# A change to a kernel

A Trainium2 kernel in raw Bass. Each change is traced through the code before it is run; then its result is given, and at the end why.

## The inputs

The reference program's inputs, by name, type and shape:

~~~text
L0_attn_x: float32 [8, 256, 128]
L0_attn_Wq: float32 [128, 1024]
L0_attn_Wk: float32 [128, 1024]
L0_attn_Wv: float32 [128, 1024]
L0_attn_Wo: float32 [1024, 128]
L0_attn_W_feat: float32 [64, 128]
L0_ffn_expert_sel: float32 [32, 128]
L0_ffn_keys: float32 [32, 128, 64]
L0_ffn_values: float32 [32, 64, 128]
L1_attn_ln0_w: float32 [128]
L1_attn_ln0_b: float32 [128]
L1_attn_ln1_w: float32 [4, 128]
L1_attn_ln1_b: float32 [4, 128]
L1_attn_ln2_w: float32 [4, 128]
L1_attn_ln2_b: float32 [4, 128]
L1_attn_time_decay: float32 [4, 128]
L1_attn_time_first: float32 [4, 128]
L1_attn_tmk: float32 [4, 128]
L1_attn_tmv: float32 [4, 128]
L1_attn_tmr: float32 [4, 128]
L1_attn_Wk: float32 [4, 128, 128]
L1_attn_Wv: float32 [4, 128, 128]
L1_attn_Wr: float32 [4, 128, 128]
L1_attn_Wo: float32 [4, 128, 128]
L1_attn_cmk: float32 [4, 128]
L1_attn_cmr: float32 [4, 128]
L1_attn_Wck: float32 [4, 512, 128]
L1_attn_Wcv: float32 [4, 128, 512]
L1_attn_Wcr: float32 [4, 128, 128]
L1_ffn_gate_w: float32 [16, 128]
L1_ffn_w_gate: float32 [16, 128, 64]
L1_ffn_w_up: float32 [16, 128, 64]
L1_ffn_w_down: float32 [16, 64, 128]
L1_ffn_sw_gate: float32 [128, 64]
L1_ffn_sw_up: float32 [128, 64]
L1_ffn_sw_down: float32 [64, 128]
~~~

## The kernel

This version passes the check below. Parts that the changes do not touch are left out, as marked.

~~~python
from contextlib import ExitStack
import concourse.bass as bass
from concourse import mybir
F32 = mybir.dt.float32
BF16 = mybir.dt.bfloat16
ALU = mybir.AluOpType
ACT = mybir.ActivationFunctionType
AX = mybir.AxisListType
P = 128
B, T = 8, 256
N = B * T
G = 512
NG = N // G
# ... lines 14 to 19 left out
E1, K1 = 16, 8
C1 = E1 // 2 + 1
# ... lines 22 to 33 left out
PER_GROUP = [
# ... lines 35 to 39 left out
    (C1, ["g_done", "u_done", "silu_done", "su_done", "h1_done", "down1_done"]),
    (C1 - 1, ["cbc_done"]),
# ... lines 42 to 48 left out
SEMS = [
    "masks_in", "x_in_1", "x_in_2", "x_in_3", "x_in_4", "wqkv_in", "wfeat_in", "wo_in", "const_in", "sel0_in", "keys_in", "vals_in", "wrwkv_in", "vec_in",
    "rgate_in", "wgu_in", "wdn_in", "esel_in", "sel1_in",
    "ln_centered", "ln_squared", "ln_var", "ln_logged", "ln_rstd", "ln_normed",
    "const_ready", "sel_ready", "ones_ready",
# ... lines 54 to 69 left out
def two_blocks(nc, ins, out):
    with ExitStack() as ctx:
        def sb(name, shape, dt=F32):
            return ctx.enter_context(nc.sbuf_tensor(name, shape, dt))
        S = {name: ctx.enter_context(nc.semaphore(name)) for name in SEMS}
        bank = [ctx.enter_context(nc.psum_tensor(f"bank{i}", [P, G], F32)) for i in range(8)]
        x = sb("x", [P, N])
        nrm = sb("nrm", [P, N])
# ... lines 78 to 85 left out
        big = sb("big", [P, 4096 + 2 * C1 * P + C1 * P])
# ... lines 87 to 90 left out
        rgate = sb("rgate", [P, E1])
        wgu = big[:, 4096:4096 + 2 * C1 * P].rearrange("p (s e) -> p s e", s=2)
        wdn = big[:, 4096 + 2 * C1 * P:4096 + 2 * C1 * P + C1 * P].rearrange("p (c d) -> p c d", c=C1)
        sel = sb("sel", [3 * E0, C0 * P], BF16)
# ... lines 95 to 98 left out
        stack = sb("stack", [P, 2, 2, G])
# ... lines 100 to 124 left out
        minus_half = sb("minus_half", [P, E1])
# ... lines 126 to 135 left out
        def group(buf, g):
            return buf[:, (g - 1) * G:g * G] if isinstance(g, int) else buf[:, bass.ds((g - 1) * G, G)]
# ... lines 138 to 140 left out
        def _(sp):
            sp.dma_start(consts[:, 0:2 * P], dram["consts"][:, 0:2 * P]).then_inc(S["const_in"], 16)
            for g in range(1, NG + 1):
                sp.dma_start(group(x, g), dram["x"][:, (g - 1) * G:g * G]).then_inc(S[f"x_in_{g}"], 16)
# ... lines 145 to 160 left out
            sp.wait_ge(S["sel_ready"], 1)
            sp.dma_start(self32[0:3 * E1, 0:(C1 - 1) * P], dram["sel1"]).then_inc(S["sel1_in"], 16)
            with sp.Fori(1, NG + 1) as g:
# ... lines 164 to 167 left out
        h1 = stack[:, :, :, :].rearrange("p a b c -> p (a b c)")[:, 0:SEQ * T1].rearrange("p (s t) -> p s t", s=SEQ)
        h2 = stack[:, :, :, :].rearrange("p a b c -> p (a b c)")[:, 1024:1024 + SEQ * T1].rearrange("p (s t) -> p s t", s=SEQ)
# ... lines 170 to 221 left out
        SIDE1 = (xk, xv, xr, hn1)
# ... lines 223 to 230 left out
        def norm_moe1(j):
            return 4 * NG + j
        @block.tensor
        def _(pe):
# ... lines 235 to 241 left out
            def logits(n, E, b):
                static, sq, w = (SIDE0[2], None, esel) if E == E0 else (SIDE1[2], tokens_sq, rgate)
                cols = E0 if E == E0 else E1 + 1
                fixed(pe)
                pe.wait_ge(S["rng_ready"], n + 1)
                if E == E1:
                    pe.wait_ge(S["sq_ready"], n - NG + 1)
                for t in range(NT):
                    mm = pe.matmul(bank[b][:, t * cols:t * cols + E], static[:, t * P:(t + 1) * P], w[:, :],
                                   start=True, stop=True)
                    if E == E1:
# ... lines 253 to 263 left out
            for g in range(1, NG + 1):
                pe.wait_ge(S[f"x_in_{g}"], 16)
                center_group(g, group(x, g), g - 1)
# ... lines 267 to 287 left out
            def attend_group(g, first, final):
# ... lines 289 to 297 left out
                def features(p, s, h):
# ... lines 299 to 302 left out
                    pe.matmul(bank[FEAT[f % 2]][:, :], wfeat[:, h, :], stack[:, s, h, :], start=True,
# ... lines 304 to 341 left out
                for p in range(NP + 2):
                    a, c, d = p < NP, 1 <= p <= NP, p >= 2
                    side = not first
                    if a:
                        proj(p, 0)
                    if side and p == 0:
                        pe.wait_ge(S["x1_added"], j + 1)
                        center_group(norm_moe0(j), group(x, j), OUT)
                    if c:
                        score(p - 1, 0)
                    if p == NP and not final:
                        values(g + 1, 0)
                    if p == NP + 1 and not final:
# ... lines 355 to 361 left out
                    if p == NP and not final:
                        values(g + 1, 1)
                    if p == NP + 1 and not final:
# ... lines 365 to 374 left out
                    if p == NP and not final:
# ... lines 376 to 381 left out
                    if p == NP and not final:
# ... lines 383 to 395 left out
                    if p == NP + 1 and not final:
# ... lines 397 to 402 left out
            with pe.Fori(1, NG - 1) as j:
# ... lines 404 to 407 left out
            pe.wait_ge(S["sel_ready"], 1)
            SIDE = 7
            def experts0(g, first):
                pe.wait_ge(S["gt_copied"], g + 1)
                def up(c):
                    pe.wait_ge(S["relu_done"], 16 * g + max(c - 1, 0))
                    pe.matmul(bank[2 + c % 2][:, :], keys[:, c * P:(c + 1) * P], group(nrm, g),
                              start=True, stop=True).then_inc(S["up_done"], 1)
                    pe.wait_ge(S["h_done"], 16 * g + max(c - 1, 0))
                    pe.matmul(bank[4 + c % 2][:, :], sel[:, c * P:(c + 1) * P], group(gt, g),
# ... lines 418 to 424 left out
                for c in range(C0 + 2):
# ... lines 426 to 429 left out
                    if first:
                        if c == 1:
                            pe.wait_ge(S["x1_added"], NG + 1)
                            center_group(norm_moe0(NG), group(x, NG), SIDE)
# ... lines 434 to 439 left out
                    else:
                        j = g - 1
                        if c == 1:
                            pe.wait_ge(S["x2_added"], j + 1)
                            pe.wait_ge(S["gt_copied"], NG + 1)
                            center_group(norm_pre(j), group(x, j), SIDE)
# ... lines 446 to 453 left out
            with pe.Fori(1, NG) as j:
# ... lines 455 to 516 left out
            def center_moe1(j):
# ... lines 518 to 520 left out
                center_group(norm_moe1(j), group(x, j), TAIL[j - 1])
            def variance_moe1(j):
                variance_group(norm_moe1(j), SIDE1[0], TAIL[j - 1])
            for s in range(STEPS):
# ... lines 525 to 535 left out
                if s == 0:
                    pe.wait_ge(S["x2_added"], NG + 1)
                    center_group(norm_pre(NG), group(x, NG), SIDE)
# ... lines 539 to 542 left out
                if s == ITEMS:
                    pe.wait_ge(S["gw_sq"], 1)
                    pe.wait_ge(S["normed1"], ITEMS)
                    pe.matmul(bank[CEN1][:, 0:E1], ones, msk[:, 0, 0:E1], start=True,
                              stop=True).then_inc(S["gw_ss"], 1)
                    pe.wait_ge(S["rgate_in"], 16)
                if s == LAST + 6:
                    pe.wait_ge(S["normed2"], ITEMS)
                    logits(NG + 1, E1, CEN2)
# ... lines 552 to 562 left out
                if s == LAST + 8:
                    turn_gates(NG + 1, E1, CEN2)
            pe.wait_ge(S["wgu_in"], 16)
            pe.wait_ge(S["wdn_in"], 16)
            pe.wait_ge(S["sel_ready"], 2)
            def experts1(g, first, final):
                pe.wait_ge(S["gt_copied"], NG + g + 1)
                def up1(c):
                    m = P
                    fixed(pe)
                    pe.wait_ge(S["silu_done"], C1 * g + max(c - 1, 0))
                    pe.matmul(bank[0 + c % 2][0:m, :], wgu[:, 0, c * P:c * P + m], group(nrm, g),
                              start=True, stop=True).then_inc(S["g_done"], 1)
                    fixed(pe)
                    pe.wait_ge(S["su_done"], C1 * g + max(c - 1, 0))
                    pe.matmul(bank[2 + c % 2][0:m, :], wgu[:, 1, c * P:c * P + m], group(nrm, g),
                              start=True, stop=True).then_inc(S["u_done"], 1)
                    if c < C1 - 1:
                        fixed(pe)
                        pe.wait_ge(S["h1_done"], C1 * g + max(c - 1, 0))
                        pe.matmul(bank[4 + c % 2][:, :], sel[0:3 * E1, c * P:(c + 1) * P],
                                  group(gt[0:3 * E1, :], g), start=True, stop=True).then_inc(S["cbc_done"], 1)
                def down1(c):
                    m = P
                    if c == 0:
                        pe.wait_ge(S["y_added"], g)
                    pe.wait_ge(S["h1_done"], C1 * g + c + 1)
                    pe.matmul(bank[6][:, :], wdn[0:m, c, :], hh[0:m, c % 3, :], start=(c == 0),
                              stop=(c == C1 - 1)).then_inc(S["down1_done"], 1)
                for c in range(C1 + 2):
                    if c < C1:
                        up1(c)
                    if c >= 2:
                        down1(c - 2)
                    if first and c == 0:
                        pe.wait_ge(S["x3_added"], NG)
                        pe.wait_ge(S["ck_relu"], FC * ITEMS)
                        center_group(norm_moe1(NG), group(x, NG), SIDE)
                    if first and c == 1:
                        variance_group(norm_moe1(NG), SIDE1[0], SIDE)
                    if not final and c == 3:
                        pe.wait_ge(S["gt_copied"], NG + g + 1)
                        pe.wait_ge(S["ln_normed"], 5 * NG)
                        logits(NG + g + 1, E1, SIDE)
                    if not final and c == 8:
                        turn_gates(NG + g + 1, E1, SIDE)
            experts1(1, True, False)
            with pe.Fori(2, NG) as g:
                experts1(g, False, False)
            experts1(NG, False, True)
        @block.scalar
        def _(act):
# ... lines 615 to 632 left out
            def gate_exp(n, E, by_tanh=False):
                if E == E1:
# ... lines 635 to 641 left out
            def square_tokens(n):
                act.wait_ge(S["rng_ready"], n + 1)
                act.wait_ge(S["logit_done"], n)
                act.activation(tokens_sq, SIDE1[2], ACT.Square).then_inc(S["sq_ready"], 1)
# ... lines 646 to 656 left out
            def attend_group(g, side):
                def squares(p, s):
                    act.wait_ge(S["proj_done"], 16 * g + 2 * p + s + 1)
                    act.wait_ge(S["feat_done"], 32 * g + (4 * (p - 1) + 2 * s + 2 if p else 0))
                    act.activation(stack[0:64, s, 0, :], bank[PROJ[s]][0:64, :], ACT.Identity)
                    act.activation(stack[64:128, s, 0, :], bank[PROJ[s]][0:64, :],
# ... lines 663 to 682 left out
            with act.Fori(1, NG - 1) as j:
# ... lines 684 to 686 left out
            def ln0_affine(j):
                act.wait_ge(S["ln_normed"], norm_ln0(j))
                act.activation(group(rs, j), twice, ACT.Identity, bias=Ccol(2),
                               scale=Ccol(1)).then_inc(S["ln0_affined"], 1)
            def experts0(g, first):
                for c in range(C0):
# ... lines 693 to 695 left out
                    if first:
# ... lines 697 to 714 left out
            with act.Fori(1, NG) as j:
# ... lines 716 to 811 left out
            def square_moe1(j):
                square_group(norm_moe1(j), SIDE1, TAIL[j - 1])
            def log_moe1(j):
                log_group(norm_moe1(j), SIDE1, TAIL[j - 1])
            def exp_moe1(j):
                exp_group(norm_moe1(j), SIDE1)
            for s in range(STEPS):
# ... lines 819 to 851 left out
                if s == LAST + 6:
                    gate_exp(NG + 1, E1)
# ... lines 854 to 865 left out
            square_group(norm_moe1(NG), SIDE1, SIDE)
            rstd_group(norm_moe1(NG), SIDE1, SIDE)
            def experts1(g, final):
                for c in range(C1):
                    m = P
                    act.wait_ge(S["g_done"], C1 * g + c + 1)
                    act.wait_ge(S["su_done"], C1 * g + max(c - 1, 0))
                    act.activation(hr[0:m, c % 2, :], bank[0 + c % 2][0:m, :], ACT.Silu).then_inc(S["silu_done"], 1)
                    if not final and c == 1:
                        square_tokens(NG + g + 1)
                    if not final and c == 5:
                        gate_exp(NG + g + 1, E1, by_tanh=True)
            with act.Fori(1, NG) as g:
                experts1(g, False)
            experts1(NG, True)
        @block.gpsimd
        def _(pool):
# ... lines 883 to 885 left out
            def attention_input(g):
                pool.wait_ge(S["ln_normed"], g if isinstance(g, int) else NG)
                pool.wait_ge(S["proj_done"], 16 * g)
                pool.tensor_copy(ng[:, :], group(nrm, g)).then_inc(S["ng_ready"], 1)
            def routing_input(n, i, dst, g):
                pool.wait_ge(S["ln_normed"], i)
                pool.wait_ge(S["logit_done"], n)
                if dst is SIDE1[2]:
                    pool.wait_ge(S["sq_ready"], n - NG)
                pool.tensor_copy(dst, group(nrm, g)).then_inc(S["rng_ready"], 1)
            def inverse_norms(j):
                pool.wait_ge(S["ss_guard"], j + 1)
                pool.wait_ge(S["logit_scaled"], 2 * j)
                pool.tensor_tensor(gsr[:, :], gsum[:, :], ones_half(NT), ALU.pow).then_inc(S["ss_inv"], 1)
            attention_input(1)
            pool.wait_ge(S["sel0_in"], 16)
            pool.tensor_copy(sel[:, :], self32[:, :]).then_inc(S["sel_ready"], 1)
            attention_input(2)
            with pool.Fori(1, NG - 1) as j:
                routing_input(j, norm_moe0(j), SIDE0[2], j)
                attention_input(j + 2)
            routing_input(NG - 1, norm_moe0(NG - 1), SIDE0[2], NG - 1)
            routing_input(NG, norm_moe0(NG), SIDE0[2], NG)
            pool.wait_ge(S["x2_added"], NG + 1)
            pool.memset(h1[:, :, 0:1], 0.0)
            pool.memset(h2[:, :, 0:1], 0.0)
            for i in range(2):
                pool.memset(kp[i].rearrange("p (s t) -> p s t", s=SEQ)[:, :, 0:1], FAR)
            pool.memset(e3b[:, :], 0.0)
            pool.memset(e4b[:, :], 0.0)
            pool.memset(kvb[:, :], 0.0)
            pool.memset(reset[:, :], 0.0).then_inc(S["ones_ready"], 1)
            pool.wait_ge(S["ones_ready"], 1)
            pool.memset(reset[:, :].rearrange("p (s t) -> p s t", s=SEQ)[:, :, 0:1], FAR).then_inc(S["ones_ready"], 1)
            def key_below_max(n):
                pool.wait_ge(S["p_scanned"], n + 1)
                pool.wait_ge(S["k_copied"], n + 1)
                if n >= 1:
                    pool.wait_ge(S["e4_done"], n)
                pool.tensor_tensor(seqs(a2), cur(kp[n % 2]), cur(pm), ALU.subtract).then_inc(S["a2_done"], 1)
            def weigh_value(n):
                pool.wait_ge(S["e4_done"], n + 1)
                pool.wait_ge(S["v_copied"], n + 1)
                if n >= 1:
                    pool.wait_ge(S["aa_scanned"], n)
                pool.tensor_tensor(cur(kvb[:, :]), cur(e4b[:, :]), seqs(vs[n % 2]), ALU.mult).then_inc(S["kv_done"], 1)
            def own_value(n):
                pool.wait_ge(S["e2_done"], n + 1)
                pool.wait_ge(S["v_copied"], n + 1)
                pool.tensor_tensor(t2, e2, vs[n % 2], ALU.mult).then_inc(S["t2_done"], 1)
            def state_den(n):
                pool.wait_ge(S["e1_done"], n + 1)
                pool.wait_ge(S["bb_scanned"], n + 1)
                pool.tensor_tensor(seqs(t3), seqs(e1), prev(bb[:, :]), ALU.mult).then_inc(S["t3_done"], 1)
            def denominator(n):
                pool.wait_ge(S["e2_done"], n + 1)
                pool.wait_ge(S["t3_done"], n + 1)
                if n >= 1:
                    pool.wait_ge(S["den2_done"], n)
                pool.tensor_tensor(dn, e2, t3, ALU.add).then_inc(S["den_done"], 1)
            def state_num(n):
                pool.wait_ge(S["e1_done"], n + 1)
                pool.wait_ge(S["aa_scanned"], n + 1)
                pool.tensor_tensor(seqs(t1), seqs(e1), prev(aa[:, :]), ALU.mult).then_inc(S["t1_done"], 1)
            def numerator(n):
                pool.wait_ge(S["t1_done"], n + 1)
                pool.wait_ge(S["t2_done"], n + 1)
                if n >= 1:
                    pool.wait_ge(S["rw_done"], n)
                pool.tensor_tensor(num, t1, t2, ALU.add).then_inc(S["num_done"], 1)
            def shift2(n):
                pool.wait_ge(S["affined2"], n + 1)
                if n >= 1:
                    pool.wait_ge(S["mixed2"], 2 * n)
                pool.tensor_tensor(seqs(dif2), h2[:, :, 1:T1], h2[:, :, 0:T], ALU.subtract).then_inc(S["diff2"], 1)
            def add_ffn(n):
                g = n % NG + 1
                pool.wait_ge(S["kv_gated"], n + 1)
                pool.wait_ge(S["centered2"], n + 1)
                pool.tensor_tensor(group(rs, g), kvg, group(rs, g), ALU.add).then_inc(S["x_out"], 1)
            for s in range(STEPS):
                do(key_below_max, s)
# ... lines 968 to 973 stand in the diff
                if s == LAST + 5:
                    pool.wait_ge(S["gw_guard"], 1)
                    pool.tensor_tensor(gn[:, 3, 0:E1], gn[:, 2, 0:E1], ones_half(E1), ALU.pow).then_inc(S["gw_inv"], 1)
                    inverse_norms(1)
                do(state_num, s)
# ... lines 979 to 986 stand in the diff
        @block.vector
        def _(dve):
            def norm_group(i, side, dst):
                dve.wait_ge(S["ln_rstd"], i)
                dve.tensor_tensor(dst, side[1], side[3], ALU.mult).then_inc(S["ln_normed"], 1)
            dve.memset(minus_half[:, :], -0.5)
            dve.memset(lg[:, :, :], UNUSED)
            dve.memset(top2[:, :, :], UNUSED)
            dve.memset(v_aug[:, :, :, HD:HD + 1], 1.0).then_inc(S["const_ready"], 1)
            dve.wait_ge(S["const_ready"], 1)
            def guard_norms(j, b):
                raw = bank[b][:, 0:NT * (E1 + 1)].rearrange("p (t e) -> p t e", t=NT)
                dve.wait_ge(S["logit_done"], NG + j + 1)
                dve.tensor_scalar(gsum[:, :], raw[:, :, E1], NORM_EPS2, None, ALU.max).then_inc(S["ss_guard"], 1)
            def copy_logits(j, E, K, b):
                base = 0 if E == E0 else NG
                n = base + j + 1
                dve.wait_ge(S["logit_done"], n)
                dve.wait_ge(S["gate_exp"], base + j)
                if E == E0:
                    dve.tensor_copy(lg[:, :, 0:E], bank[b][:, 0:NT * E].rearrange("p (t e) -> p t e", t=NT)
                                    ).then_inc(S["logit_copied"], 1)
                    dve.wait_ge(S["logit_copied"], n)
                    dve.tensor_scalar(gn[:, :, 0:E], lg[:, :, 0:E], SIG_MIN, None,
                                      ALU.max).then_inc(S["logit_bounded"], 1)
                else:
                    raw = bank[b][:, 0:NT * (E + 1)].rearrange("p (t e) -> p t e", t=NT)
                    dve.wait_ge(S["ss_inv"], j + 1)
                    dve.tensor_tensor(lg[:, :, 0:E], raw[:, :, 0:E],
                                      gsr[:, :].unsqueeze(2).to_broadcast([P, NT, E]),
                                      ALU.mult).then_inc(S["logit_scaled"], 1)
                    dve.wait_ge(S["logit_scaled"], 2 * j + 1)
                    dve.tensor_tensor(lg[:, :, 0:E], lg[:, :, 0:E],
                                      gn[:, 3, 0:E].unsqueeze(1).to_broadcast([P, NT, E]),
                                      ALU.mult).then_inc(S["logit_scaled"], 1)
                    dve.wait_ge(S["logit_scaled"], 2 * j + 2)
                    dve.sem_inc(S["logit_copied"], 1)
                    fixed(dve)
                    dve.wait_ge(S["logit_copied"], n)
                for t in range(NT):
                    last = dve.max(top[:, t, :], lg[:, t, 0:E])
                last.then_inc(S["top_found"], 1)
            def choose(j, E, K):
                n = (0 if E == E0 else NG) + j + 1
                if K < 8:
                    dve.wait_ge(S["top_found"], n)
                    dve.tensor_copy(top2[:, :, 0:K], top[:, :, 0:K]).then_inc(S["top_packed"], 1)
                    fixed(dve)
                    dve.wait_ge(S["top_packed"], n)
                else:
                    fixed(dve)
                    dve.wait_ge(S["top_found"], n)
                for t in range(NT):
                    if K < 8:
                        last = dve.match_replace(repl[:, t, :], top2[:, t, :], lg[:, t, :], TAKEN)
                    else:
                        last = dve.match_replace(repl[:, t, 0:E], top[:, t, :], lg[:, t, 0:E], TAKEN)
                last.then_inc(S["top_replaced"], 1)
                dve.wait_ge(S["top_replaced"], n)
                dve.tensor_scalar(msk[:, :, 0:E], repl[:, :, 0:E], TAKEN, None,
                                  ALU.is_equal).then_inc(S["gate_mask"], 1)
            def weigh(j, E, by_tanh=False):
                n = (0 if E == E0 else NG) + j + 1
                dve.wait_ge(S["gate_exp"], n)
                if by_tanh:
                    dve.tensor_scalar(gs[:, :, 0:E], ex[:, :, 0:E], 0.5, None, ALU.mult).then_inc(S["gate_sum"], 1)
                    dve.wait_ge(S["gate_sum"], n)
                    dve.tensor_scalar(gr[:, :, 0:E], gs[:, :, 0:E], 0.5, None, ALU.add).then_inc(S["gate_recip"], 1)
                else:
                    dve.tensor_scalar(gs[:, :, 0:E], ex[:, :, 0:E], 1.0, None, ALU.add).then_inc(S["gate_sum"], 1)
                    dve.wait_ge(S["gate_sum"], n)
                    dve.reciprocal(gr[:, :, 0:E], gs[:, :, 0:E]).then_inc(S["gate_recip"], 1)
                dve.wait_ge(S["gate_recip"], n)
                dve.wait_ge(S["gate_mask"], n)
                dve.tensor_tensor(gm[:, :, 0:E], gr[:, :, 0:E], msk[:, :, 0:E], ALU.mult).then_inc(S["gate_masked"], 1)
                dve.wait_ge(S["gate_masked"], n)
                if E == E1:
                    dve.tensor_reduce(gsum[:, :], gm[:, :, 0:E], AX.X, ALU.add).then_inc(S["gate_norm"], 1)
                    dve.wait_ge(S["gate_norm"], 3 * j + 1)
                    dve.reciprocal(den[:, 0, :], gsum[:, :]).then_inc(S["gate_norm"], 1)
                    dve.wait_ge(S["gate_norm"], 3 * j + 2)
                    dve.tensor_tensor(gr[:, :, 0:E], gm[:, :, 0:E],
                                      den[:, 0, :].unsqueeze(2).to_broadcast([P, NT, E]),
                                      ALU.mult).then_inc(S["gate_norm"], 1)
                    dve.wait_ge(S["gate_norm"], 3 * j + 3)
            def split(j, E):
                base = 0 if E == E0 else NG
                n = base + j + 1
                gates = gm if E == E0 else gr
                dve.wait_ge(S["gt_done"], base + j)
                hi, mid, lo = (parts[:, :, i * E:(i + 1) * E] for i in range(3))
                dve.tensor_copy(hi, gates[:, :, 0:E]).then_inc(S["part_hi"], 1)
                dve.wait_ge(S["part_hi"], n)
                dve.tensor_tensor(r1[:, :, 0:E], gates[:, :, 0:E], hi, ALU.subtract).then_inc(S["part_r1"], 1)
                dve.wait_ge(S["part_r1"], n)
                dve.tensor_copy(mid, r1[:, :, 0:E]).then_inc(S["part_mid"], 1)
                dve.wait_ge(S["part_mid"], n)
                dve.tensor_tensor(lo, r1[:, :, 0:E], mid, ALU.subtract).then_inc(S["parts_ready"], 1)
            def copy_gates(j, E, b):
                n = (0 if E == E0 else NG) + j + 1
                dve.wait_ge(S["gt_done"], n)
                dve.tensor_copy(group(gt[0:3 * E, :], j),
                                bank[b][0:3 * E, :].bitcast(BF16)[:, 0:G]).then_inc(S["gt_copied"], 1)
            for g in range(1, NG + 1):
                dve.wait_ge(S["ln_rstd"], g)
                dve.tensor_tensor(group(nrm, g), bank[g - 1][:, :], lnr[:, g - 1, :], ALU.mult).then_inc(S["ln_normed"], 1)
            PROJ, SC, AV, YT, OUT = (0, 1), 4, 5, 6, 7
            def values(g, k):
                dve.wait_ge(S["av_done"], 16 * g - (8 if k < NT else 0))
                dve.wait_ge(S["v_done"], 8 * g + k + 1)
                t, half, hv = k % NT, k // NT, H // 2
# ... lines 1098 to 1108 stand in the diff
                    dve.wait_ge(S["score_done"], 32 * g + 4 * p + i + 1)
                    dve.wait_ge(S["av_done"], 16 * g + (2 * (p - 1) + i // 2 + 1 if p else 0))
                    dve.tensor_tensor(scores[:, i, :], bank[SC][:, 0:3 * P], causal, ALU.mult).then_inc(S["masked"], 1)
                def normalise(p, b):
                    n = 2 * p + b
                    av = bank[AV][:, 0:4 * (HD + 1)].rearrange("p (h j e) -> p h j e", h=2, j=2)
                    dve.wait_ge(S["av_done"], 16 * g + n + 1)
                    dve.tensor_scalar(den[:, b, :], av[:, :, :, HD], DEN_EPS, None, ALU.add).then_inc(S["den_ready"], 1)
                    dve.wait_ge(S["den_ready"], 32 * g + 2 * n + 1)
                    dve.reciprocal(rden[:, b, :], den[:, b, :]).then_inc(S["den_ready"], 1)
                    dve.wait_ge(S["den_ready"], 32 * g + 2 * n + 2)
                    dve.wait_ge(S["yt_done"], 8 * g + p)
                    for h in range(2):
                        ins_ = dve.tensor_tensor(ynorm[:, 2 * b:2 * b + 2, h, :], av[:, h, :, 0:HD],
                                                 rden[:, b, 2 * h:2 * h + 2].unsqueeze(2).to_broadcast([P, 2, HD]),
                                                 ALU.mult)
                    ins_.then_inc(S["ynormed"], 1)
                def copy_yt(p):
                    dve.wait_ge(S["yt_done"], 8 * g + p + 1)
                    dve.wait_ge(S["wo_done"], 8 * g + p)
                    dve.tensor_copy(yt[:, :], bank[YT][:, :]).then_inc(S["yt_copied"], 1)
                j = g - 1
                for p in range(NP + 2):
                    a, c, d = p < NP, 1 <= p <= NP, p >= 2
                    side, ahead = not first, not final
                    if c:
                        mask(p - 1, 0)
                    if p == NP and ahead:
                        values(g + 1, 0)
                    if p == NP + 1 and ahead:
                        values(g + 1, 4)
# ... lines 1140 to 1148 stand in the diff
                        values(g + 1, 5)
# ... lines 1150 to 1156 stand in the diff
                        mask(p - 1, 2)
                    if side and p == 1:
                        copy_logits(j, E0, K0, OUT)
                    if p == NP and ahead:
                        values(g + 1, 2)
                    if c:
                        normalise(p - 1, 0)
                    if side and p == 2:
                        copy_gates(j, E0, OUT)
                    if side and p == 1:
                        choose(j, E0, K0)
                    if c:
                        mask(p - 1, 3)
                    if p == NP and ahead:
                        values(g + 1, 3)
                    if c:
                        normalise(p - 1, 1)
                    if side and p == 1:
                        weigh(j, E0)
                        split(j, E0)
                dve.wait_ge(S["wo_done"], 8 * g + 8)
                xg = group(x, g)
                dve.tensor_tensor(xg, bank[OUT][:, :], xg, ALU.add).then_inc(S["x1_added"], 1)
            for k in range(2 * NT):
                values(1, k)
            dve.wait_ge(S["masks_in"], 16)
            dve.tensor_copy(identb[:, :], ident).then_inc(S["const_ready"], 1)
            attend_group(1, True, False)
            with dve.Fori(1, NG - 1) as j:
                attend_group(j + 1, False, False)
            attend_group(NG, False, True)
            SIDE = 7
            def experts0(g, first):
                for c in range(C0):
                    dve.wait_ge(S["relu_done"], 16 * g + c + 1)
                    dve.wait_ge(S["gbc_done"], 16 * g + c + 1)
                    dve.wait_ge(S["down_done"], 16 * g + max(c - 2, 0))
                    dve.tensor_tensor(hh[:, c % 3, :], bank[4 + c % 2][:, :], hr[:, c % 2, :],
                                      ALU.mult).then_inc(S["h_done"], 1)
                    if first:
                        if c == 4:
                            norm_group(norm_moe0(NG), SIDE0, group(nrm, NG))
                        if c == 6:
                            copy_logits(NG, E0, K0, SIDE)
                        if c == 8:
                            choose(NG, E0, K0)
                        if c == 9:
                            weigh(NG, E0)
                        if c == 10:
                            split(NG, E0)
                        if c == 12:
                            copy_gates(NG, E0, SIDE)
                    else:
                        if c == 4:
                            norm_group(norm_pre(g - 1), SIDE0, SIDE0[2])
                        if c == 9:
                            norm_group(norm_ln0(g - 1), SIDE0, twice)
                dve.wait_ge(S["down_done"], 16 * g + C0)
                xg = group(x, g)
                dve.tensor_tensor(xg, bank[6][:, :], xg, ALU.add).then_inc(S["x2_added"], 1)
            experts0(1, True)
            with dve.Fori(1, NG) as j:
                experts0(j + 1, False)
            dve.wait_ge(S["decay_exp"], L)
            dve.wait_ge(S["ones_ready"], 2)
            dve.tensor_scalar(negdec[:, :], expdec[:, :], -1.0, None, ALU.mult).then_inc(S["decay_neg"], 1)
            dve.wait_ge(S["decay_neg"], 1)
            def norm1(n):
                dve.wait_ge(S["rstd1"], n + 1)
                if n >= 1:
                    dve.wait_ge(S["affined1"], n)
                dve.tensor_tensor(hn1, bank[0][:, :], rs1, ALU.mult).then_inc(S["normed1"], 1)
            def affine1(n):
                l = n // NG
                dve.wait_ge(S["normed1"], n + 1)
                dve.tensor_scalar(h1[:, :, 1:T1], seqs(hn1), vec[:, l, LNW:LNW + 1], vec[:, l, LNB:LNB + 1],
# ... lines 1233 to 1301 left out
            def add_output(n):
# ... lines 1303 to 1305 left out
                dve.tensor_tensor(group(rs, g), bank[3][:, :], group(rs, g), ALU.add).then_inc(S["x_mid"], 1)
# ... lines 1307 to 1314 left out
            def mix2(n, i):
                l = n // NG
                dve.wait_ge(S["diff2"], n + 1)
                if n >= 1:
                    if i == 0:
                        dve.wait_ge(S["ck_done"], 4 * n)
                    else:
                        dve.wait_ge(S["cr_done"], n)
                dve.scalar_tensor_tensor(out=seqs((xck, xcr)[i]), in0=seqs(dif2), scalar=vec[:, l, CMK + i:CMK + i + 1],
                                         in1=h2[:, :, 0:T], op0=ALU.mult, op1=ALU.add).then_inc(S["mixed2"], 1)
            def bound_cr(n):
                dve.wait_ge(S["cr_done"], n + 1)
                if n >= 1:
                    dve.wait_ge(S["cr_sig"], n)
                dve.tensor_scalar(ecr, bank[4][:, :], SIG_MIN, None, ALU.max).then_inc(S["cr_bounded"], 1)
            def gate_ffn(n):
                dve.wait_ge(S["cr_sig"], n + 1)
                dve.wait_ge(S["cv_done"], n + 1)
                if n >= 1:
                    dve.wait_ge(S["x_out"], n)
                dve.tensor_tensor(kvg, bank[5][:, :], scr, ALU.mult).then_inc(S["kv_gated"], 1)
            def norm_group_moe1(j):
                norm_group(norm_moe1(j), SIDE1, group(nrm, j))
            def add_rwkv(n):
                g = n - LAST + 1
                dve.wait_ge(S["x_out"], n + 1)
                dve.tensor_tensor(group(x, g), group(x, g), group(rs, g), ALU.add).then_inc(S["x3_added"], 1)
            for s in range(STEPS):
                finish(norm_group_moe1, s - 6)
                do(shift1, s - 1)
                do(mix1, s - 1, 0)
                do(norm2, s - 3)
                do(affine2, s - 3)
                do(receive_den, s - 2)
                do(mix1, s - 1, 1)
                if s == LAST + 7:
                    weigh(1, E1)
                do(mix2, s - 3, 0)
                if s == LAST + 7:
                    split(1, E1)
                do(mix1, s - 1, 2)
                do(gate_ffn, s - 4)
                do(running_max, s - 1)
                do(receive, s - 2)
                do(own_minus_past, s - 1)
                do(past_below_max, s - 1)
                do(own_below, s - 1)
                do(add_output, s - 2)
                if s == LAST + 6:
                    guard_norms(1, 1)
                if s == 1:
                    norm_group(norm_pre(NG), SIDE0, SIDE0[2])
                do(own_above, s - 1)
                do(mix2, s - 3, 1)
                if s == LAST + 6:
                    dve.wait_ge(S["gw_inv"], 1)
                    copy_logits(1, E1, K1, 1)
                if s == LAST + 7:
                    copy_gates(1, E1, 1)
                do(scan_bb, s - 1)
                do(bound_r, s - 1)
                do(scan_aa, s - 1)
                do(norm1, s)
                do(affine1, s)
                if s == ITEMS:
                    dve.wait_ge(S["gw_ss"], 1)
                    dve.tensor_scalar(gn[:, 2, 0:E1], bank[0][:, 0:E1], NORM_EPS2, None,
                                      ALU.max).then_inc(S["gw_guard"], 1)
                if s - 4 >= LAST:
                    do(add_rwkv, s - 4)
                if s == 2:
                    norm_group(norm_ln0(NG), SIDE0, twice)
                if s == LAST + 6:
                    choose(1, E1, K1)
                do(bound_cr, s - 3)
# ... lines 1390 to 1398 stand in the diff
                    dve.wait_ge(S["silu_done"], n + 1)
                    dve.wait_ge(S["u_done"], n + 1)
                    if c < C1 - 1:
                        dve.wait_ge(S["h1_done"], C1 * g + c)
                        dve.tensor_tensor(yt[:, :], bank[2 + c % 2][:, :], hr[:, c % 2, :], ALU.mult).then_inc(S["su_done"], 1)
                        dve.wait_ge(S["su_done"], n + 1)
                        dve.wait_ge(S["cbc_done"], (C1 - 1) * g + c + 1)
                        dve.wait_ge(S["down1_done"], C1 * g + max(c - 2, 0))
                        dve.tensor_tensor(hh[:, c % 3, :], bank[4 + c % 2][:, :], yt[:, :], ALU.mult).then_inc(S["h1_done"], 1)
                    else:
                        dve.wait_ge(S["down1_done"], C1 * g + c - 2)
                        dve.tensor_tensor(hh[0:m, c % 3, :], bank[2 + c % 2][0:m, :], hr[0:m, c % 2, :],
# ... lines 1411 to 1416 stand in the diff
                        if c == 4:
                            copy_logits(g + 1, E1, K1, SIDE)
                        if c == 5:
                            choose(g + 1, E1, K1)
                        if c == 6:
                            weigh(g + 1, E1, by_tanh=True)
                            split(g + 1, E1)
                        if c == C1 - 1:
                            copy_gates(g + 1, E1, SIDE)
# ... lines 1426 to 1434 stand in the diff
    i = {k: np.asarray(v) for k, v in inputs.items()}
    c = lambda k: i["L1_attn_" + k]
    eye = np.eye(P, dtype=np.float32)
    tri = np.triu(np.ones((P, P), np.float32))
    one = np.ones((P, P), np.float32)
    consts = np.concatenate([eye - one / P, one / P, eye, one, tri, one, tri], axis=1)
    def selector(E, chunks):
        s = np.zeros((3 * E, chunks * P), np.float32)
        for part in range(3):
            for e in range(E):
                s[part * E + e, e * 64:(e + 1) * 64] = 1.0
        return s
    wf = i["L0_attn_W_feat"]
    half = np.full((HD, NF), -0.5, np.float32)
    wfeat = np.stack([np.concatenate([wf, half]), np.concatenate([half, wf])], axis=1)
    lay = []
    for l in range(L):
        ws = [c("Wk")[l].T, c("Wv")[l].T, c("Wr")[l].T, c("Wo")[l].T]
        ws += [c("Wck")[l][j * P:(j + 1) * P].T for j in range(FC)]
        ws += [c("Wcr")[l].T]
        ws += [c("Wcv")[l][:, j * P:(j + 1) * P].T for j in range(FC)]
        lay.append(np.stack(ws, axis=1))
    wrwkv = np.stack(lay, axis=1)
    vec = np.zeros((P, L + 1, NVEC), np.float32)
    for l in range(L):
        for j, k in enumerate(("ln1_w", "ln1_b", "tmk", "tmv", "tmr", "time_decay", "time_first",
                               "ln2_w", "ln2_b", "cmk", "cmr")):
            vec[:, l, j] = c(k)[l]
    vec[:, L, 0] = LN_EPS
    vec[:, L, 1] = c("ln0_w")
    vec[:, L, 2] = c("ln0_b")
    m = lambda k: i["L1_ffn_" + k]
    ed = lambda a: a.transpose(1, 0, 2).reshape(P, E1 * 64)
    pad = np.zeros((P, 64), np.float32)
    wgu = np.stack([np.concatenate([ed(m("w_gate")), m("sw_gate"), pad], axis=1),
                    np.concatenate([ed(m("w_up")), m("sw_up"), pad], axis=1)], axis=1)
    wdn = np.zeros((P, C1, P), np.float32)
    wdn[:, :C1 - 1] = m("w_down").reshape(C1 - 1, P, P).transpose(1, 0, 2)
    wdn[:64, C1 - 1] = m("sw_down")
    return {k: f(v) for k, v in {
        "x": i["L0_attn_x"].transpose(2, 0, 1).reshape(P, N),
        "consts": consts,
        "wq": i["L0_attn_Wq"], "wk": i["L0_attn_Wk"], "wv": i["L0_attn_Wv"],
        "wfeat": wfeat,
        "wo": i["L0_attn_Wo"].reshape(NP, P, P).transpose(1, 0, 2),
        "vec": vec,
        "esel": i["L0_ffn_expert_sel"].T,
        "sel0": selector(E0, C0),
        "keys": i["L0_ffn_keys"].transpose(1, 0, 2).reshape(P, E0 * 64),
        "vals": i["L0_ffn_values"].reshape(C0, P, P).transpose(1, 0, 2),
        "wrwkv": wrwkv,
        "rgate": m("gate_w").T,
        "wgu": wgu, "wdn": wdn,
        "sel1": selector(E1, C1 - 1),
    }.items()}
def kernel(**inputs):
    import numpy as _np
    import concourse.bacc as _bacc
    from concourse import mybir as _mybir
    from concourse.bass_utils import run_bass_kernel_spmd as _run
    nc = _bacc.Bacc("TRN2", target_bir_lowering=False, num_devices=1)
    laid = arrays_for(inputs)
    arrays, args = {}, {}
    for name, a in laid.items():
        arrays[f"in_{name}_dram"] = a
        args[name] = nc.dram_tensor(f"in_{name}_dram", a.shape, _mybir.dt.from_np(a.dtype), kind="ExternalInput").ap()
    out = nc.dram_tensor("out_dram", (P, N), F32, kind="ExternalOutput").ap()
    two_blocks(nc, args, out)
    r = _run(nc, [arrays], core_ids=[0])
    got = r.results[0]["out_dram"]
    return _np.ascontiguousarray(_np.asarray(got).reshape(P, B, T).transpose(1, 2, 0))
~~~

## The check

Each version is built for the chip and then run in the instruction-level simulator with its race detector on. The run must end, and the outputs must be finite and agree with the reference within bounds. A version can fail by a data race, a semaphore race, a deadlock, NaN or inf, wrong values, a read of memory that it has not written, or a refusal by the build. The simulator fills memory that was never written with NaN and refuses most reads of bytes that still belong to an earlier tile.

## Change 1, to the kernel above

~~~diff
--- before.py
+++ after.py
@@ -968,6 +968,9 @@
                 do(weigh_value, s)
                 do(own_value, s)
                 if s == LAST + 4:
+                    pool.wait_ge(S["sel1_in"], 16)
+                    pool.tensor_copy(sel[0:3 * E1, 0:(C1 - 1) * P],
+                                     self32[0:3 * E1, 0:(C1 - 1) * P]).then_inc(S["sel_ready"], 1)
                     routing_input(NG + 1, norm_moe1(1), SIDE1[2], 1)
                 do(state_den, s)
                 do(denominator, s)
@@ -979,8 +982,6 @@
                 do(shift2, s - 1)
                 do(numerator, s)
                 do(add_ffn, s - 2)
-            pool.wait_ge(S["sel1_in"], 16)
-            pool.tensor_copy(sel[0:3 * E1, 0:(C1 - 1) * P], self32[0:3 * E1, 0:(C1 - 1) * P]).then_inc(S["sel_ready"], 1)
             with pool.Fori(1, NG) as g:
                 routing_input(NG + g + 1, norm_moe1(g + 1), SIDE1[2], g + 1)
                 inverse_norms(g + 1)
@@ -1098,11 +1099,13 @@
                 dve.tensor_copy(v_aug[:, t, half * hv:(half + 1) * hv, 0:HD],
                                 bank[PROJ[k % 2]][:, :].rearrange("p (h e) -> p h e", h=hv)).then_inc(S["v_evac"], 1)
             def attend_group(g, first, final):
-                def copies(p, s):
+                def copy_odd(p, s):
                     dve.wait_ge(S["proj_done"], 16 * g + 2 * p + s + 1)
                     dve.wait_ge(S["feat_done"], 32 * g + (4 * (p - 1) + 2 * s + 2 if p else 0))
                     y = stack[64:128, s, 1, :]
                     dve.tensor_copy(y, bank[PROJ[s]][64:128, :]).then_inc(S["odd_copied"], 1)
+                def square_odd(p, s):
+                    y = stack[64:128, s, 1, :]
                     dve.wait_ge(S["odd_copied"], 16 * g + 2 * p + s + 1)
                     dve.tensor_tensor(stack[0:64, s, 1, :], y, y, ALU.mult).then_inc(S["stack_odd"], 1)
                 def mask(p, i):
@@ -1140,9 +1143,11 @@
                     if d:
                         copy_yt(p - 2)
                     if a:
-                        copies(p, 0)
+                        copy_odd(p, 0)
                     if c:
                         mask(p - 1, 1)
+                    if a:
+                        square_odd(p, 0)
                     if p == NP and ahead:
                         values(g + 1, 1)
                     if p == NP + 1 and ahead:
@@ -1150,7 +1155,8 @@
                         values(g + 1, 6)
                         values(g + 1, 7)
                     if a:
-                        copies(p, 1)
+                        copy_odd(p, 1)
+                        square_odd(p, 1)
                     if side and p == 0:
                         norm_group(norm_moe0(j), SIDE0, group(nrm, j))
                     if c:
@@ -1390,9 +1396,8 @@
                 if s == ITEMS - 3:
                     dve.wait_ge(S["rgate_in"], 16)
                     dve.tensor_tensor(msk[:, 0, 0:E1], rgate[:, :], rgate[:, :], ALU.mult).then_inc(S["gw_sq"], 1)
-            norm_group(norm_moe1(NG), SIDE1, group(nrm, NG))
             SIDE = 7
-            def experts1(g, final):
+            def experts1(g, first, final):
                 for c in range(C1):
                     m = P
                     n = C1 * g + c
@@ -1411,6 +1416,8 @@
                                           ALU.mult).then_inc(S["su_done"], 1)
                         dve.wait_ge(S["su_done"], n + 1)
                         dve.sem_inc(S["h1_done"], 1)
+                    if first and c == 6:
+                        norm_group(norm_moe1(NG), SIDE1, group(nrm, NG))
                     if not final:
                         if c == 3:
                             guard_norms(g + 1, SIDE)
@@ -1426,9 +1433,10 @@
                 dve.wait_ge(S["down1_done"], C1 * g + C1)
                 xg = group(x, g)
                 dve.tensor_tensor(xg, bank[6][:, :], xg, ALU.add).then_inc(S["y_added"], 1)
-            with dve.Fori(1, NG) as g:
-                experts1(g, False)
-            experts1(NG, True)
+            experts1(1, True, False)
+            with dve.Fori(2, NG) as g:
+                experts1(g, False, False)
+            experts1(NG, False, True)
 def arrays_for(inputs):
     import numpy as np
     f = lambda a: np.ascontiguousarray(a)
~~~

### Trace

1. The diff, hunk by hunk.
   - Pool, `s == LAST + 4`: adds a wait on `sel1_in` and a copy of `self32` into `sel`, with `sel_ready` +1, before `routing_input(NG + 1, ...)`.
   - Pool, after the step loop: the same wait and copy are removed.
   - DVE `attend_group`: `copies` splits into `copy_odd` (bank `PROJ[s]` to `stack[64:128, s, 1, :]`, `odd_copied`) and `square_odd` (to `stack[0:64, s, 1, :]`, `stack_odd`).
   - DVE step p: `mask(p - 1, 1)` now stands between `copy_odd(p, 0)` and `square_odd(p, 0)`; the s = 1 pair stays adjacent.
   - DVE, after the step loop: `norm_group(norm_moe1(NG), SIDE1, group(nrm, NG))` is removed; `experts1` gains `first`.
   - DVE `experts1`: the same `norm_group` returns under `if first and c == 6`, ahead of the side work of that trip.
   - DVE calls: `experts1(1, True, False)`, a loop from 2 to NG, `experts1(NG, False, True)`.

2. Constants. B·T = 2048 and G = 512 give NG = 4. E1 = 16 gives C1 = 9. The experts0 loops call `experts0(j + 1, False)` for j in `Fori(1, NG)` after `experts0(1, True)`, so the end is exclusive and j runs 1, 2, 3. The new DVE calls give g = 1, then 2 and 3, then 4. Group 1 is executed once and the set matches the PE's calls `experts1(1, True, False)`, `Fori(2, NG)`, `experts1(NG, False, True)`.

3. The `sel` copy. Could it overwrite selectors that experts0 still reads? The PE reads `sel` in `up` of experts0. Pool has earlier passed `pool.wait_ge(S["x2_added"], NG + 1)`. The DVE raises `x2_added` for a group only after `down_done` reaches 16·g + C0, and the PE's matmuls complete in program order, as the Trainium skill's TensorE page says. The last group's `sel` reads lie before that. The source is covered by `pool.wait_ge(S["sel1_in"], 16)`, and SP issues that DMA after `sel_ready` ≥ 1, which Pool's first copy supplies. The reader is behind `pe.wait_ge(S["sel_ready"], 2)`. No cycle arises: SP needs only value 1. That move closes.

4. The split of `copies`. `square_odd(p, s)` waits `odd_copied` ≥ 16·g + 2p + s + 1. For g = 1, p = 0, s = 0 that is 17, and `copy_odd(0, 0)` has just raised it. The order of increments on `odd_copied` and `stack_odd` is s = 0 then s = 1, as before. `y` is rebuilt in `square_odd` with the same slice, and only one SBUF buffer is involved. Data is safe.

5. Could the interposed `mask(p - 1, 1)` stall? It waits for `score_done` ≥ 32·g + 4(p − 1) + 2. If the PE needs `stack_odd` of (p, 0) before it issues that score, the two would block each other. The PE's position for score 1 against the features of s = 0 is in lines left out, so this stays open and carries no weight.

6. The moved `norm_group`. It waits `ln_rstd` ≥ 20, multiplies `side[1]` by `side[3]` into `nrm` group 4, and raises `ln_normed`. Who needs that increment? Counting `ln_normed`: the first DVE loop gives 4. `norm_moe0` gives 3 in attention plus 1 in experts0(1), making 8. `norm_pre` gives 3 plus 1 at s == 1, making 12. `norm_ln0` gives 3 plus 1 at s == 2, making 16. `norm_moe1(j)` is 4·NG + j, so groups 1 to 4 are numbers 17 to 20. The PE's SIDE work `center_group(norm_moe1(NG), ...)` sits in experts1, so group 4's increment is number 20 and the moved line makes it. The body of `finish` is left out, but were it to include group 4, the passing version's separate line would produce a duplicate numbered 20, against the numbering.

7. The consumer on the PE, untouched by the diff. In `experts1(g, first, final)`:
   `if not final and c == 3:` `pe.wait_ge(S["gt_copied"], NG + g + 1)`, `pe.wait_ge(S["ln_normed"], 5 * NG)`, then `logits(NG + g + 1, E1, SIDE)`.
   5·NG is 20. At g = 1 this wait stands after `up1(3)` and `down1(1)`, and before `up1(4)`.

8. Hand run, g = 1. The first values waited for are C1·g + c + 1.
   - c = 0: the PE issues `up1(0)`, then centers group 4 into bank 7. DVE makes `su_done` and `h1_done` 10.
   - c = 1: `up1(1)` and the variance matmul into bank 7. DVE continues to 11.
   - c = 2: `up1(2)`, `down1(0)`. DVE reaches 12.
   - c = 3: `up1(3)`, `down1(1)`, then the PE stops at `ln_normed` ≥ 20 with the count at 19 at most.
   - DVE at c = 3: it finishes the h product, 13, skips the `c == 6` test, then enters `guard_norms(g + 1, SIDE)`, whose first wait is `dve.wait_ge(S["logit_done"], NG + j + 1)` with j = 2, that is 7. That increment comes from the `logits(NG + 2, ...)` the PE has not issued.

9. Can the DVE reach c = 6 another way? Even past `guard_norms`, c = 4 needs `u_done` ≥ 9 + 4 + 1 = 14, from `up1(4)`, which is behind the PE's stop. So the norm at c == 6 depends on PE work twice over, and the PE depends on that norm. Engine queues run their streams in order; the PE's reordering covers only LDWEIGHTS, per the Trainium skill's TensorE page, and does not pass a semaphore wait on a later instruction to completion.

10. Could another engine raise `ln_normed`? The printed increments are all in DVE code; Pool only waits on it, in `attention_input` and `routing_input`. Pool itself at g = 1 needs 18 and then `logit_done`, and at g = 3 needs 20. ACT's `rstd_group(norm_moe1(NG), ...)` runs before its experts1 and gives `ln_rstd` but no `ln_normed`. Before the change the DVE raised number 20 ahead of its c = 0, with only PE work of c = 0 and 1 needed, though DVE handling of `su_done` for c = 0 was not required by `up1(1)`: that wait is C1·g + 0. The old order thus had no cycle.

11. Weighing. The `sel` move and the copy/square split show no data fault; the mask placement is open on hidden lines. The certain fault is the cycle: PE at c == 3 of group 1 waits for `ln_normed` 20, the DVE waits for `logit_done` 7 at its c == 3, and number 20 lies at c == 6. It occurs on every schedule, with nothing wrong in values or memory found earlier. The forecast is a deadlock in the first `experts1` group.

Verdict before the run: it deadlocks (chance of passing: 3 in 100).

### Result

The version deadlocked.

~~~text
DeadlockException: Deadlock detected!
simulate(): machine quiescent with 6 timeline(s) still parked — deadlock:
  Core 0: DVE waits for PE, PE waits for DVE.
  The program has branches, so an instruction said to be still to come may never run.
  Core 0: DVE is stuck at I-8886 (TensorScalarPtr, kernel.py:1001): logit_done (Sem147) is 6 and must be >= 7. PE I-3065 (Matmult, kernel.py:253) would add 1, but comes 9 instructions after I-3056, where PE is stuck; 1 more instruction would add to it.
  Core 0: PE is stuck at I-3056 (EventSemaphore, just before kernel.py:250): ln_normed (Sem124) is 19 and must be >= 20. DVE I-8934 (TensorTensor, kernel.py:992) would add 1, but comes 28 instructions after I-8886, where DVE is stuck.
  Core 0: SP is stuck at I-9265 (FusedRegOps, just before kernel.py:165): y_added (Sem249) is 1 and must be >= 2. DVE I-8974 (TensorTensor, kernel.py:1435) would add 1, but comes 49 instructions after I-8886, where DVE is stuck; 2 more instructions would add to it.
  Core 0: PL is stuck at I-6151 (RegisterAlu, just before kernel.py:899): ss_guard (Sem238) is 2 and must be >= 3. DVE I-8886 (TensorScalarPtr, kernel.py:1001) would add 1, but DVE is stuck at it; 1 more instruction would add to it.
  Core 0: ACT is stuck at I-5447 (EventSemaphore, just before kernel.py:873): g_done (Sem242) is 13 and must be >= 14. PE I-3068 (Matmult, kernel.py:574) would add 1, but comes 11 instructions after I-3056, where PE is stuck; 22 more instructions would add to it.
~~~

## Trying a fix

Steps 8 and 9 found this cycle: PE holds at `ln_normed` 19 of 20, DVE at `logit_done` 6 of 7. The set-off is `if first and c == 6:`. Increment 20 must precede `guard_norms` at c == 3; c == 2 keeps the norm deferred inside `experts1`.

~~~diff
--- before.py
+++ after.py
@@ -1417,5 +1417,5 @@
                         dve.wait_ge(S["su_done"], n + 1)
                         dve.sem_inc(S["h1_done"], 1)
-                    if first and c == 6:
+                    if first and c == 2:
                         norm_group(norm_moe1(NG), SIDE1, group(nrm, NG))
                     if not final:
~~~

The DVE products for c = 0 to 2 need only PE work issued before the PE's c == 3 wait, and ACT finishes `rstd_group` before its first Silu. Number 20 can therefore arrive and release the logits. The remaining risk is hidden storage: if `hh` or `yt` shares bytes with `SIDE1[1]` or `SIDE1[3]`, the norm reads overwritten data. The mask placement has already run. A pass is likely. Chance of passing: 86 in 100.

The patched version passed the check.

The run confirms that the twentieth `ln_normed` now comes before the DVE needs the logits; the patched version was not run on a chip. The patch cures the cycle and keeps all three moves, with the norm deferred by fewer trips than at `c == 6`. Because the test stands ahead of `guard_norms`, `c == 3` would break the cycle too. The risk over `hh` and `yt` rested on left-out storage lines; the check found no fault there.

## Why change 1 failed

The rule comes from the code: an in-order stream cannot reach an increment placed after a wait that depends on it. Before the change the norm stood ahead of the DVE's `experts1` loop, and needed from the PE only the centring and variance of its first two trips. A chip would hang too (not run): the Trainium skill's page on debugging hangs names unsatisfiable semaphore waits as a cause.

The trace in hindsight. Steps 7 to 9 decided it, with the placement at `c == 6` from step 1 and the number 20 from step 6. Step 6 leaned on the body of `finish`, which is left out; the count in the message supports it. Step 5 left the placement of `mask(p - 1, 1)` open on hidden PE lines. The stall lay in the later `experts1`, and the patched version keeps that split and passes, so this order does not deadlock in the simulator. The `sel` move closed in step 3 is kept there as well.

To carry over. When an increment is moved later in an engine's stream, find each wait that counts it. Check that the engine, before it reaches the new place, needs nothing from behind that wait, directly or through another engine.
